# A change to a kernel

A Trainium2 kernel in raw Bass. Each change is traced through the code before it is run; then its result is given, and at the end why.

## The inputs

From the reference program:

~~~python
kernel_name = 'mk_gnn_preln_d2_gnn_r16_5e939a'
~~~

The reference program's inputs, by name, type and shape:

~~~text
x: float32 [6250, 256]
src: int32 [106250]
dst: int32 [106250]
edge_type_8: int32 [106250]
L0_gnn_W_rel: float32 [3, 8, 256, 256]
L0_gnn_W_root: float32 [3, 256, 256]
L0_gnn_bias: float32 [3, 256]
L1_gnn_Wv: float32 [256, 256]
L1_gnn_bv: float32 [256]
L1_gnn_wq: float32 [256]
L1_gnn_bq: float32 []
L1_gnn_wk: float32 [256]
L1_gnn_bk: float32 []
~~~

## The kernel

This version passes the check below. Parts that the changes do not touch are left out, as marked.

~~~python
import numpy as np
import concourse.bass as bass
from concourse import mybir
from contextlib import ExitStack
F32 = mybir.dt.float32
I32 = mybir.dt.int32
ALU = mybir.AluOpType
ACT = mybir.ActivationFunctionType
AX = mybir.AxisListType
P = 128
EPS = 1e-5
SLOPE = 0.2
FAR = 1e30
LEAST_MAX = -1e29
def gnn_program(nc, x, src, dst, etype, w_rel, w_root, bias, wv, bv, wq, bq, wk, bk, out):
    N, D = x.shape
    E = src.shape[0]
    L, R = w_rel.shape[0], w_rel.shape[1]
    K = D // P
    NT = (N + P - 1) // P
    LAST = N - (NT - 1) * P
    PAIRS = NT // 2
    assert NT % 2 == 1 and D == K * P and R % 2 == 0
    USES = [PAIRS + 1, PAIRS]
    MEAN = -(-E * P // N)
    CHUNK = 3
    CHUNKS = -(-(MEAN + P) // (P * CHUNK))
    assert CHUNKS % 2 == 0
    SLOTS = CHUNK * CHUNKS
    BLOCK = SLOTS * P
    MAXB = -(-E // BLOCK) + 1
    EROWS = 125
    ECOLS = E // EROWS
    assert E == EROWS * ECOLS
    PADROWS = -(-MAXB * BLOCK // (EROWS * ECOLS))
    EPAD = E * (1 + PADROWS)
    G16 = 16
    GCOLS = -(-E // (P * G16))
    NGROUPS = P * GCOLS
    TROWS = NT * P * R
    HROW = D + 4
    TW = R * D
    CW = CHUNK * P
    tables = [nc.dram_tensor(f"table{l}", (TROWS, D), F32, kind="Internal").ap() for l in range(L)]
    tables_by_node = [t.rearrange("(n r) d -> n (r d)", r=R) for t in tables]
    h_table = nc.dram_tensor("h_table", (NT * P, HROW), F32, kind="Internal").ap()
    code_dram = nc.dram_tensor("code_dram", (EPAD,), I32, kind="Internal").ap()
    dst_dram = nc.dram_tensor("dst_dram", (EPAD,), F32, kind="Internal").ap()
    ctx = ExitStack()
    with ctx:
        def sb(name, shape, dt=F32):
            return ctx.enter_context(nc.sbuf_tensor(name, shape, dt))
        def sem(name):
            return ctx.enter_context(nc.semaphore(name))
        def sems(name, n):
            return [sem(f"{name}{k}") for k in range(n)]
        root = sb("root", [P, NT, D])
        gathered = sb("gathered", [P, 2, SLOTS, HROW])
        masks = sb("masks", [P, 2, SLOTS, P])
        weights = sb("weights", [P, K, (R + 1) * D])
        stage = sb("stage", [P, 2, TW])
        code = sb("code", [P, NT + 1, SLOTS], I32)
        local = sb("local", [P, NT + 1, SLOTS])
        index = [sb(f"index{b}", [P, SLOTS], I32) for b in range(2)]
        x_tile = sb("x_tile", [P, 2, D])
        z = sb("z", [P, 2, D])
        xT = sb("xT", [P, 2, K, P])
        bias_row = sb("bias_row", [P, D])
        wv_sb = sb("wv_sb", [P, K, D])
        bv_row = sb("bv_row", [P, D])
        wq_row = sb("wq_row", [P, D])
        wk_row = sb("wk_row", [P, D])
        bqk = sb("bqk", [P, 2])
        h_row = sb("h_row", [P, 2, HROW])
        product = sb("product", [P, D])
        summed = sb("summed", [P, D])
        key = sb("key", [P, NT + 1])
        far_max = sb("far_max", [P, NT + 1])
        far_sum = sb("far_sum", [P, NT + 1])
        all_sum = sb("all_sum", [P, NT + 1])
        stats = sb("stats", [P, 6])
        mean_var = sb("mean_var", [P, 2])
        std = sb("std", [P, 1])
        rstd = sb("rstd", [P, 1])
        eps = sb("eps", [P, 1])
        chunk_max = sb("chunk_max", [P, CHUNKS])
        top = sb("top", [P, 1])
        neg_max = sb("neg_max", [P, 1])
        chunk_sum = sb("chunk_sum", [P, CHUNKS])
        denom = sb("denom", [P, 3])
        ident = sb("ident", [P, P])
        node_row = sb("node_row", [P, P])
        tile_base = sb("tile_base", [P, NT + 1])
        starts = sb("starts", [1, NT], I32)
        extra_blocks = sb("extra_blocks", [1, 1], I32)
        far_code = sb("far_code", [P, SLOTS], I32)
        far_dst = sb("far_dst", [P, SLOTS])
        far_local = sb("far_local", [P, SLOTS])
        scores = [weights[:, b, 0:SLOTS * P] for b in range(2)]
        attn = stage[:, :, :].rearrange("p b w -> p (b w)")[:, 0:SLOTS * P]
        prep = gathered[:, :, :, :].rearrange("p b s d -> p (b s d)")
        at = [0]
        def room(rows, cols, dt=F32):
            part = prep[0:rows, at[0]:at[0] + cols]
            at[0] += cols
            return part if dt == F32 else part.bitcast(dt)
        src_i, type_i, dst_i = (room(EROWS, ECOLS, I32) for _ in range(3))
        dst_f = room(EROWS, ECOLS)
        at[0] = 0
        groups = room(P, GCOLS * G16)
        least, most = room(P, GCOLS), room(P, GCOLS)
        from_end, from_start = room(P, GCOLS), room(P, GCOLS)
        last_node = room(P, NT)
        meets = room(P, NT * GCOLS).rearrange("p (t g) -> p t g", g=GCOLS)
        other = room(P, NT * GCOLS).rearrange("p (t g) -> p t g", g=GCOLS)
        ends, over_all = room(P, 2 * NT), room(P, 2 * NT)
        start_f, length, top_length = room(1, NT), room(1, NT), room(1, 1)
        block_edges, over = room(1, 64), room(1, 64)
        assert MAXB <= 64 and at[0] <= 2 * SLOTS * HROW
        BOUNDS_STEPS = 10
        SOME = 9
        BESIDE = 3
        CONSTS = 12
        sum_ps = [ctx.enter_context(nc.psum_tensor(f"sum_ps{b}", [P, 512], F32)) for b in range(2)]
        turn_ps = ctx.enter_context(nc.psum_tensor("turn_ps", [P, K, P], F32))
        NB = R // 2 + 1
        bank = [ctx.enter_context(nc.psum_tensor(f"bank{q}", [P, 512], F32)) for q in range(NB)]
        score_ps, attn_ps = bank[0:2], bank[2:4]
        consts_ready = sem("consts_ready")
        prep_step = sem("prep_step")
        prep_dma = sem("prep_dma")
        groups_loaded, numbers_ready = sem("groups_loaded"), sem("numbers_ready")
        bounds_step = sem("bounds_step")
        ends_reduced = sem("ends_reduced")
        starts_ready = sem("starts_ready")
        blocks_loaded = sem("blocks_loaded")
        blocks_local = sem("blocks_local")
        params_loaded = sem("params_loaded")
        weights_loaded = sem("weights_loaded")
        x_first, x_some, x_rest = sem("x_first"), sem("x_some"), sem("x_rest")
        x_loaded = sems("x_loaded", 2)
        stats_ready, mv_ready, rstd_ready = sem("stats_ready"), sem("mv_ready"), sem("rstd_ready")
        std_ready = sem("std_ready")
        z_ready = sems("z_ready", 2)
        turned = sems("turned", 2)
        xT_ready = sems("xT_ready", 2)
        transformed = sems("transformed", 2)
        evacuated = sems("evacuated", NB)
        stored = sems("stored", 2)
        index_ready = sems("index_ready", 2)
        arrived = [sems(f"arrived{b}_", CHUNKS) for b in range(2)]
        mask_ready = sems("mask_ready", 2)
        aggregated = [sems(f"aggregated{b}_", CHUNKS) for b in range(2)]
        summed_ready, residual_ready = sem("summed_ready"), sem("residual_ready")
        h_ready = sems("h_ready", 2)
        h_biased = sems("h_biased", 2)
        dot_ready = sem("dot_ready")
        qk_ready = sems("qk_ready", 2)
        h_stored = sems("h_stored", 2)
        code_shifted = sem("code_shifted")
        masked = sems("masked", 2)
        score_turned = sem("score_turned")
        scored = sems("scored", CHUNKS)
        leaked = sem("leaked")
        max_done = sem("max_done")
        top_ready = sem("top_ready")
        neg_max_ready = sem("neg_max_ready")
        exp_ready = sem("exp_ready")
        attn_turned = sems("attn_turned", CHUNKS)
        attn_ready = sems("attn_ready", CHUNKS)
        denom_step = sem("denom_step")
        out_ready = sems("out_ready", 2)
        out_stored = sems("out_stored", 2)
        far_loaded, far_index, far_arrived, far_localised = (
            sem("far_loaded"), sem("far_index"), sem("far_arrived"), sem("far_localised"))
        far_mask, far_aggregated, far_done = sem("far_mask"), sem("far_aggregated"), sem("far_done")
        f_loaded, f_index, f_arrived, f_localised = (
            sem("f_loaded"), sem("f_index"), sem("f_arrived"), sem("f_localised"))
        f_mask, f_masked, f_turned, f_scored, f_done = (
            sem("f_mask"), sem("f_masked"), sem("f_turned"), sem("f_scored"), sem("f_done"))
        f_top, f_neg, f_exp, f_inverse = sem("f_top"), sem("f_neg"), sem("f_exp"), sem("f_inverse")
        f_back, f_attn, f_aggregated = sem("f_back"), sem("f_attn"), sem("f_aggregated")
        f_sums, f_leaked = sem("f_sums"), sem("f_leaked")
        def settle(eng, *values):
            for value in values:
                if not isinstance(value, int):
                    eng.lower_val(value)
            eng.wait_ge(consts_ready, CONSTS)
        def over_tiles(eng, body):
            with eng.Fori(0, PAIRS) as j:
                body(2 * j, j, 0)
                body(2 * j + 1, j, 1)
            body(NT - 1, PAIRS, 0)
        def slot_columns(t, b, c):
            return t[:, b, CHUNK * c:CHUNK * (c + 1), :]
        def columns(t, c):
            return t[:, CW * c:CW * (c + 1)]
        loaded_extra = {}
        def load_extra_blocks(eng):
            eng.wait_ge(blocks_local, 1)
            loaded_extra[eng.engine] = eng.value_load(extra_blocks[0:1, 0:1], min_val=0, max_val=MAXB)
        def extra(eng):
            return loaded_extra[eng.engine]
        def further(eng, body):
            with eng.Fori(0, extra(eng)) as k:
                with eng.Fori(0, NT) as i:
                    body(k, i)
        def attention_phases(eng, body):
            n = extra(eng)
            with eng.Fori(0, NT) as i:
                body("max", -1, i, i, 0)
            further(eng, lambda k, i: body("max", k, i, (1 + k) * NT + i, 0))
            with eng.Fori(0, NT) as i:
                body("first sum", -1, i, (1 + n) * NT + i, i)
            further(eng, lambda k, i: body("sum", k, i, (2 + n + k) * NT + i, (1 + k) * NT + i))
            further(eng, lambda k, i: body("apply", k, i, (2 + n + n + k) * NT + i, (1 + n + k) * NT + i))
        block = ctx.enter_context(nc.Block())
        @block.gpsimd
        def _(pool):
            pool.iota(node_row[:, :], [[1, P]], base=0, channel_multiplier=0,
                      allow_small_or_imprecise_dtypes=True).then_inc(consts_ready, 1)
            pool.iota(tile_base[:, :], [[P, NT + 1]], base=0, channel_multiplier=0,
                      allow_small_or_imprecise_dtypes=True).then_inc(consts_ready, 1)
            pool.memset(ident[:, :], 0.0).then_inc(prep_step, 1)
            steps = [1]
            def step(instruction):
                steps[0] += 1
                instruction.then_inc(prep_step, 1)
                pool.wait_ge(prep_step, steps[0])
            pool.wait_ge(prep_step, 1)
            pool.affine_select(out=ident[:, :], in_=ident[:, :], compare_op=ALU.not_equal, fill=1.0, base=0,
                               pattern=[[-1, P]], channel_multiplier=1).then_inc(consts_ready, 1)
            pool.memset(far_max[:, :], LEAST_MAX).then_inc(consts_ready, 1)
            pool.memset(far_sum[:, :], 1e-30).then_inc(consts_ready, 1)
            pool.memset(eps[:, :], EPS).then_inc(consts_ready, 1)
            pool.memset(all_sum[:, :], 1e-30).then_inc(consts_ready, 1)
            pool.memset(root[:, NT - 1, :], 0.0).then_inc(consts_ready, 1)
            pool.memset(h_row[:, :, :], 0.0).then_inc(consts_ready, 1)
            pool.memset(code[:, NT, :], 0).then_inc(consts_ready, 1)
            pool.memset(local[:, NT, :], 0.0).then_inc(consts_ready, 1)
            pool.memset(index[1][:, :], 0).then_inc(consts_ready, 1)
            for to, of in ((src_i, src), (type_i, etype), (dst_i, dst)):
                pool.dma_start(to, of.rearrange("(p c) -> p c", p=EROWS)).then_inc(prep_dma, 16)
            pool.wait_ge(prep_dma, 48)
            step(pool.tensor_copy(dst_f, dst_i))
            step(pool.tensor_scalar(src_i, src_i, float(R), None, ALU.mult))
            step(pool.tensor_tensor(src_i, src_i, type_i, ALU.add))
            pool.dma_start(dst_dram[0:E].rearrange("(p c) -> p c", p=EROWS), dst_f).then_inc(prep_dma, 16)
            pool.dma_start(code_dram[0:E].rearrange("(p c) -> p c", p=EROWS), src_i).then_inc(prep_dma, 16)
            step(pool.memset(type_i, 0))
            step(pool.memset(dst_i.bitcast(F32), 1e6))
# ... lines 252 to 268 left out
            with pool.Fori(0, NT) as i:
                start = pool.value_load(starts[0:1, bass.ds(i, 1)], min_val=0, max_val=E)
                pool.dma_start(code[:, i, :], code_dram[bass.ds(start, BLOCK)].rearrange("(p s) -> p s", p=P)
                               ).then_inc(blocks_loaded, 16)
                pool.dma_start(local[:, i, :], dst_dram[bass.ds(start, BLOCK)].rearrange("(p s) -> p s", p=P)
                               ).then_inc(blocks_loaded, 16)
            pool.wait_ge(blocks_loaded, 32 * NT)
            pool.tensor_tensor(local[:, 0:NT, :], local[:, 0:NT, :],
                               tile_base[:, 0:NT].unsqueeze(2).to_broadcast([P, NT, SLOTS]), ALU.subtract
                               ).then_inc(blocks_local, 1)
            load_extra_blocks(pool)
            def gather_tile(l, j, b, table, width):
                use = l * USES[b] + j
                settle(pool, l * (PAIRS + 1) + j + 1, use)
                pool.wait_ge(index_ready[b], l * (PAIRS + 1) + j + 1)
                for c in range(CHUNKS):
                    settle(pool, use)
                    pool.wait_ge(aggregated[b][c], use)
                    for s in range(CHUNK * c, CHUNK * (c + 1)):
                        pool.indirect_dma_start(
                            gathered[:, b, s, 0:width], None, table,
                            bass.IndirectOffsetOnAxis(ap=index[b][:, s:s + 1], axis=0)).then_inc(arrived[b][c], 16)
            def gather_pass(l, table, width):
                over_tiles(pool, lambda i, j, b: gather_tile(l, j, b, table, width))
            def wait_tables(l):
                settle(pool, *(16 * USES[b] * (l + 1) for b in range(2)))
                for b in range(2):
                    pool.wait_ge(stored[b], 16 * USES[b] * (l + 1))
            def far_gather(x_done, wait_index, arrives, table, width):
                settle(pool, x_done + 1)
                pool.wait_ge(wait_index, x_done + 1)
                for s in range(SLOTS):
                    pool.indirect_dma_start(
                        gathered[:, 0, s, 0:width], None, table,
                        bass.IndirectOffsetOnAxis(ap=index[0][:, s:s + 1], axis=0)).then_inc(arrives, 16)
            def conv_layer(l):
                wait_tables(l)
                nb = extra(pool)
                with pool.If(nb > 0):
                    further(pool, lambda k, i: far_gather((l * nb + k) * NT + i, far_index, far_arrived,
                                                          tables[l], D))
                    pool.wait_ge(far_done, (l + 1) * nb * NT)
                gather_pass(l, tables[l], D)
            for l in range(L):
                conv_layer(l)
            for b in range(2):
                pool.wait_ge(h_stored[b], 16 * USES[b])
            nb = extra(pool)
            with pool.If(nb > 0):
# ... lines 318 to 322 left out
        def _(sp):
            def load_weights(l):
                for k in range(K):
                    sp.dma_start(weights[:, k, 0:R * D].rearrange("p (r e) -> p r e", r=R),
                                 w_rel[l, :, k * P:(k + 1) * P, :].rearrange("r p e -> p r e")
                                 ).then_inc(weights_loaded, 16)
                    sp.dma_start(weights[:, k, R * D:(R + 1) * D], w_root[l, k * P:(k + 1) * P, :]
                                 ).then_inc(weights_loaded, 16)
                sp.dma_start(bias_row[:, :], bias[l:l + 1, :].to_broadcast([P, D])).then_inc(weights_loaded, 16)
            def load_x(i, use, b, last=False):
                rows = LAST if last else P
                sp.wait_ge(z_ready[b], use)
                base = (NT - 1) * P if last else i * P
                sp.dma_start(x_tile[0:rows, b, :], x[bass.ds(base, rows), :]).then_inc(x_loaded[b], 16)
            def store_table(l, i, use, b):
                for q in range(R // 2):
                    sp.wait_ge(evacuated[q], NT * l + i + 1)
                sp.dma_start(tables_by_node[l][bass.ds(i * P, P), :], stage[:, b, :]
                             ).then_inc(stored[b], 16)
            def load_start(first, end, arrives):
                sp.dma_start(root[:, first:end, :], x[first * P:end * P, :].rearrange("(n p) d -> p n d", p=P)
                             ).then_inc(arrives, 16)
# ... lines 345 to 350 left out
            for row, of in ((bv_row, bv), (wq_row, wq), (wk_row, wk)):
                sp.dma_start(row[:, :], of.unsqueeze(0).to_broadcast([P, D])).then_inc(params_loaded, 16)
            for k, of in enumerate((bq, bk)):
                sp.dma_start(bqk[:, k:k + 1], of.unsqueeze(0).to_broadcast([P, 1])).then_inc(params_loaded, 16)
            for k in range(K):
                sp.dma_start(wv_sb[:, k, :], wv[k * P:(k + 1) * P, :]).then_inc(params_loaded, 16)
# ... lines 357 to 359 left out
            def far_load(number, i, k, done, loads):
                sp.wait_ge(done, number)
                start = sp.value_load(starts[0:1, bass.ds(i, 1)], min_val=0, max_val=E)
                at = start + (k + 1) * BLOCK
                sp.dma_start(far_code[:, :], code_dram[bass.ds(at, BLOCK)].rearrange("(p s) -> p s", p=P)
                             ).then_inc(loads, 16)
                sp.dma_start(far_dst[:, :], dst_dram[bass.ds(at, BLOCK)].rearrange("(p s) -> p s", p=P)
                             ).then_inc(loads, 16)
            def far_conv(l):
                with sp.If(nb > 0):
                    further(sp, lambda k, i: far_load((l * nb + k) * NT + i, i, k, far_done, far_loaded))
            for l in range(L - 1):
# ... lines 372 to 374 left out
                far_conv(l)
                over_tiles(sp, lambda i, j, b: store_table(l + 1, i, (l + 1) * USES[b] + j, b))
            far_conv(L - 1)
            def layer_norm_tile(i, j, b, last=False):
                load_x(i, L * USES[b] + j, b, last)
            def store_h(i, j, b):
                sp.wait_ge(qk_ready[b], 2 * (j + 1))
                sp.dma_start(h_table[bass.ds(i * P, P), :], h_row[:, b, :]).then_inc(h_stored[b], 16)
# ... lines 383 to 395 left out
            def store_out(i, j, b, last=False):
                sp.wait_ge(out_ready[b], j + 1)
                rows = LAST if last else P
                base = (NT - 1) * P if last else i * P
                sp.dma_start(out[bass.ds(base, rows), :], z[0:rows, b, :]).then_inc(out_stored[b], 16)
# ... lines 401 to 404 left out
            for b in range(2):
                sp.wait_ge(out_stored[b], 16 * USES[b])
        @block.vector
        def _(dve):
            dve.wait_ge(consts_ready, CONSTS)
            def statistics(of, t):
                nc.vector.bn_stats(stats[:, :], of).then_inc(stats_ready, 1)
                settle(dve, t + 1)
                dve.wait_ge(stats_ready, t + 1)
                nc.vector.bn_aggr(mean_var[:, :], stats[:, :]).then_inc(mv_ready, 1)
                dve.wait_ge(std_ready, t + 1)
                nc.vector.reciprocal(rstd[:, :], std[:, :]).then_inc(rstd_ready, 1)
                dve.wait_ge(mv_ready, t + 1)
                dve.wait_ge(rstd_ready, t + 1)
            def normalise(of, use, b):
                dve.wait_ge(turned[b], use)
                nc.vector.tensor_scalar(z[:, b, :], of, mean_var[:, 0:1], rstd[:, 0:1], ALU.subtract, ALU.mult
                                        ).then_inc(z_ready[b], 1)
            def evacuate(i, use, b):
                q = R // 2 - 1
                dve.wait_ge(transformed[b], NB * use + q + 1)
                dve.wait_ge(stored[b], 16 * use)
                nc.vector.tensor_copy(stage[:, b, 512 * q:512 * (q + 1)], bank[q][:, :]).then_inc(evacuated[q], 1)
                dve.wait_ge(transformed[b], NB * use + NB)
                nc.vector.tensor_tensor(root[:, i, :], bank[NB - 1][:, 0:D], bias_row[:, :], ALU.add
                                        ).then_inc(evacuated[NB - 1], 1)
            def first_norm(i, j, b):
                statistics(root[:, i, :], i)
                normalise(root[:, i, :], j, b)
            bounds = [0]
            def step(instruction):
                bounds[0] += 1
                instruction.then_inc(bounds_step, 1)
                dve.wait_ge(bounds_step, bounds[0])
            full_g = [P, NT, GCOLS]
            def per_group(a):
                return a.unsqueeze(1).to_broadcast(full_g)
            def per_tile(a):
                return a.unsqueeze(2).to_broadcast(full_g)
            def group_ranges():
                dve.wait_ge(groups_loaded, 16)
                dve.wait_ge(numbers_ready, 1)
                grouped = groups.rearrange("p (g e) -> p g e", e=G16)
                step(nc.vector.tensor_reduce(least, grouped, AX.X, ALU.min))
                step(nc.vector.tensor_reduce(most, grouped, AX.X, ALU.max))
                step(nc.vector.tensor_scalar(last_node, tile_base[:, 0:NT], float(P - 1), None, ALU.add))
            def reach_start():
                step(nc.vector.tensor_tensor(meets, per_group(most), per_tile(tile_base[:, 0:NT]), ALU.is_ge))
                step(nc.vector.tensor_tensor(other, per_group(least), per_tile(last_node), ALU.is_le))
            def both():
                step(nc.vector.tensor_tensor(meets, meets, other, ALU.mult))
            def end_of(k, number):
                step(nc.vector.tensor_tensor(other, meets, per_group(number), ALU.mult))
                step(nc.vector.tensor_reduce(ends[:, k * NT:(k + 1) * NT], other, AX.X, ALU.max))
            def block_starts():
# ... lines 460 to 467 left out
                step(nc.vector.tensor_reduce(top_length, length, AX.X, ALU.max))
                step(nc.vector.tensor_tensor(over, block_edges, top_length.to_broadcast([1, 64]), ALU.is_lt))
                step(nc.vector.tensor_reduce(top_length, over, AX.X, ALU.add))
                nc.vector.tensor_copy(extra_blocks[:, :], top_length).then_inc(starts_ready, 1)
            def before_layers(first, end):
                with dve.Fori(first, end) as j:
                    first_norm(2 * j + 1, j, 1)
                    evacuate(2 * j, j, 0)
                    first_norm(2 * j + 2, j + 1, 0)
                    evacuate(2 * j + 1, j, 1)
# ... lines 478 to 484 left out
            dve.wait_ge(x_rest, 32)
            for k, part in enumerate(parts):
                part()
                before_layers(4 + 2 * k, 6 + 2 * k)
            before_layers(4 + 2 * len(parts), PAIRS)
# ... lines 490 to 493 left out
            def list_rows(i, b):
                nc.vector.tensor_copy(index[b][:, :], code[:, i, :]).then_inc(index_ready[b], 1)
            def build_mask(i, b, compare):
                nc.vector.tensor_tensor(masks[:, b, :, :], node_row[:, :].unsqueeze(1).to_broadcast(full),
                                        local[:, i, :].unsqueeze(2).to_broadcast(full), compare
                                        ).then_inc(mask_ready[b], 1)
            def far_conv_block(number, i):
                dve.wait_ge(far_loaded, 32 * (number + 1))
# ... lines 502 to 504 left out
                dve.wait_ge(far_localised, number + 1)
                nc.vector.tensor_tensor(masks[:, 0, :, :], node_row[:, :].unsqueeze(1).to_broadcast(full),
                                        far_local[:, :].unsqueeze(2).to_broadcast(full), ALU.is_equal
                                        ).then_inc(far_mask, 1)
                dve.wait_ge(far_aggregated, number + 1)
# ... lines 510 to 512 left out
            def conv_head(l):
                settle(dve, NT * (l + 1))
                dve.wait_ge(evacuated[NB - 1], NT * (l + 1))
                with dve.If(nb > 0):
                    further(dve, lambda k, i: far_conv_block((l * nb + k) * NT + i, i))
                list_rows(0, 0)
                list_rows(1, 1)
                build_mask(0, 0, ALU.is_equal)
            def conv_tile(l, i, j, b, last):
                use = l * USES[b] + j
                if not last:
                    build_mask(i + 1, 1 - b, ALU.is_equal)
                dve.wait_ge(aggregated[b][CHUNKS - 1], use + 1)
                if not last:
                    list_rows(i + 2, b)
            def to_next_layer(l, i, j, b, last=False):
                conv_tile(l, i, j, b, last)
                use = (l + 1) * USES[b] + j
                dve.wait_ge(turned[b], use)
                nc.vector.tensor_tensor(z[:, b, :], sum_ps[b][:, 0:D], root[:, i, :], ALU.add
                                        ).then_inc(z_ready[b], 1)
                evacuate(i, use, b)
# ... lines 535 to 542 left out
            conv_head(L - 1)
            dve.wait_ge(params_loaded, 16 * (5 + K))
            def to_attention(i, j, b, last=False):
                conv_tile(L - 1, i, j, b, last)
                nc.vector.tensor_tensor(summed[:, :], sum_ps[b][:, 0:D], root[:, i, :], ALU.add
                                        ).then_inc(summed_ready, 1)
                dve.wait_ge(summed_ready, i + 1)
                dve.wait_ge(x_loaded[b], 16 * (j + 1))
                nc.vector.scalar_tensor_tensor(root[:, i, :], summed[:, :], 0.0, x_tile[:, b, :], ALU.max, ALU.add
                                               ).then_inc(residual_ready, 1)
                settle(dve, i + 1)
                dve.wait_ge(residual_ready, i + 1)
                statistics(root[:, i, :], NT + i)
                normalise(root[:, i, :], L * USES[b] + j, b)
                dve.wait_ge(h_ready[b], j + 1)
                dve.wait_ge(h_stored[b], 16 * j)
                nc.vector.tensor_tensor(h_row[:, b, 0:D], bank[b][:, 0:D], bv_row[:, :], ALU.add
                                        ).then_inc(h_biased[b], 1)
                dve.wait_ge(h_biased[b], j + 1)
                for k, row in enumerate((wq_row, wk_row)):
                    nc.vector.scalar_tensor_tensor(product[:, :], h_row[:, b, 0:D], 1.0, row[:, :], ALU.mult, ALU.mult,
                                                   accum_out=denom[:, k:k + 1]).then_inc(dot_ready, 1)
                    dve.wait_ge(dot_ready, 2 * i + k + 1)
                nc.vector.tensor_scalar(h_row[:, b, D:D + 1], denom[:, 0:1], bqk[:, 0:1], None, ALU.add
                                        ).then_inc(qk_ready[b], 1)
                nc.vector.tensor_scalar(key[:, bass.ds(i, 1)], denom[:, 1:2], bqk[:, 1:2], None, ALU.add
                                        ).then_inc(qk_ready[b], 1)
            with dve.Fori(0, PAIRS) as j:
                to_attention(2 * j, j, 0)
                to_attention(2 * j + 1, j, 1)
            to_attention(NT - 1, PAIRS, 0, last=True)
            for b in range(2):
                dve.wait_ge(turned[b], (L + 1) * USES[b])
            nc.vector.tensor_scalar(code[:, :, :], code[:, :, :], R.bit_length() - 1, None, ALU.arith_shift_right
                                    ).then_inc(code_shifted, 1)
            dve.wait_ge(code_shifted, 1)
            def lower_others(b, s0, s1):
                return nc.vector.scalar_tensor_tensor(
                    masks[:, b, s0:s1, :], masks[:, b, s0:s1, :], -FAR,
                    gathered[:, b, s0:s1, D:D + 1].to_broadcast([P, s1 - s0, P]), ALU.mult, ALU.add)
            def leaky(part):
                return nc.vector.scalar_tensor_tensor(part, part, SLOPE, part, ALU.mult, ALU.max)
            def far_attention_block(phase, k, i, number, passed):
                dve.wait_ge(f_loaded, 32 * (number + 1))
                nc.vector.tensor_scalar(index[0][:, :], far_code[:, :], R.bit_length() - 1, None,
                                        ALU.arith_shift_right).then_inc(f_index, 1)
                nc.vector.tensor_scalar(far_local[:, :], far_dst[:, :], tile_base[:, bass.ds(i, 1)], None, ALU.subtract
                                        ).then_inc(f_localised, 1)
                dve.wait_ge(f_localised, number + 1)
                nc.vector.tensor_tensor(masks[:, 0, :, :], node_row[:, :].unsqueeze(1).to_broadcast(full),
                                        far_local[:, :].unsqueeze(2).to_broadcast(full), ALU.not_equal
                                        ).then_inc(f_mask, 1)
                dve.wait_ge(f_mask, number + 1)
                dve.wait_ge(f_arrived, 16 * SLOTS * (number + 1))
                lower_others(0, 0, SLOTS).then_inc(f_masked, 1)
                dve.wait_ge(f_scored, CHUNKS * (number + 1))
                leaky(scores[0]).then_inc(f_leaked, 1)
                dve.wait_ge(f_leaked, number + 1)
                if phase == "max":
                    nc.vector.tensor_reduce(top[:, :], scores[0], AX.X, ALU.max).then_inc(f_top, 1)
                    dve.wait_ge(f_top, number + 1)
                    nc.vector.tensor_tensor(far_max[:, bass.ds(i, 1)], top[:, :], far_max[:, bass.ds(i, 1)], ALU.max
                                            ).then_inc(f_done, 1)
                    dve.wait_ge(f_done, number + 1)
                    return
                nc.vector.tensor_scalar(neg_max[:, :], far_max[:, bass.ds(i, 1)], -1.0, None, ALU.mult).then_inc(f_neg, 1)
                if phase in ("first sum", "sum"):
                    dve.wait_ge(f_exp, passed + 1)
                    if phase == "sum":
                        nc.vector.tensor_tensor(far_sum[:, bass.ds(i, 1)], chunk_sum[:, 0:1], far_sum[:, bass.ds(i, 1)], ALU.add
                                                ).then_inc(f_sums, 1)
                        dve.wait_ge(f_sums, k * NT + i + 1)
                    nc.vector.tensor_tensor(all_sum[:, bass.ds(i, 1)], chunk_sum[:, 0:1], all_sum[:, bass.ds(i, 1)], ALU.add
                                            ).then_inc(f_done, 1)
                    dve.wait_ge(f_done, number + 1)
                    return
                applied = k * NT + i
                nc.vector.reciprocal(denom[:, 2:3], all_sum[:, bass.ds(i, 1)]).then_inc(f_inverse, 1)
                for c in range(CHUNKS):
                    dve.wait_ge(f_back, CHUNKS * applied + c + 1)
                    nc.vector.tensor_copy(columns(attn, c), attn_ps[c % 2][:, 0:CW]).then_inc(f_attn, 1)
                dve.wait_ge(f_inverse, applied + 1)
                dve.wait_ge(f_aggregated, applied + 1)
                nc.vector.scalar_tensor_tensor(root[:, i, :], sum_ps[0][:, 0:D], denom[:, 2:3], root[:, i, :],
                                               ALU.mult, ALU.add).then_inc(f_done, 1)
                dve.wait_ge(f_done, number + 1)
            with dve.If(nb > 0):
                attention_phases(dve, far_attention_block)
            list_rows(0, 0)
            list_rows(1, 1)
            build_mask(0, 0, ALU.not_equal)
            build_mask(1, 1, ALU.not_equal)
            def score_chunk(i, j, b, c):
                dve.wait_ge(arrived[b][c], 16 * CHUNK * (L * USES[b] + j + 1))
                lower_others(b, CHUNK * c, CHUNK * (c + 1)).then_inc(masked[b], 1)
            def leaky_chunk(i, b, c):
                dve.wait_ge(scored[c], i + 1)
                leaky(columns(scores[b], c)).then_inc(leaked, 1)
            def max_chunk(i, b, c):
                dve.wait_ge(leaked, CHUNKS * i + c + 1)
                nc.vector.tensor_reduce(chunk_max[:, c:c + 1], columns(scores[b], c), AX.X, ALU.max
                                        ).then_inc(max_done, 1)
            def score_steps(i, j, b, first, end):
                for c in range(first, end):
                    if c < CHUNKS:
                        score_chunk(i, j, b, c)
                    if 1 <= c <= CHUNKS:
                        leaky_chunk(i, b, c - 1)
                    if c >= 2:
                        max_chunk(i, b, c - 2)
            def tile_max(i):
                dve.wait_ge(max_done, CHUNKS * (i + 1))
                nc.vector.tensor_reduce(top[:, :], chunk_max[:, :], AX.X, ALU.max).then_inc(top_ready, 1)
                dve.wait_ge(top_ready, i + 1)
                nc.vector.tensor_scalar(neg_max[:, :], top[:, :], far_max[:, bass.ds(i, 1)], -1.0, ALU.max, ALU.mult
                                        ).then_inc(neg_max_ready, 1)
            def finish(i, j, b):
                use = L * USES[b] + j
                dve.wait_ge(exp_ready, CHUNKS * (i + 1))
                nc.vector.tensor_reduce(denom[:, 0:1], chunk_sum[:, :], AX.X, ALU.add).then_inc(denom_step, 1)
                dve.wait_ge(denom_step, 3 * i + 1)
                nc.vector.tensor_scalar(denom[:, 1:2], denom[:, 0:1], far_sum[:, bass.ds(i, 1)], None, ALU.add
                                        ).then_inc(denom_step, 1)
                dve.wait_ge(denom_step, 3 * i + 2)
                nc.vector.reciprocal(denom[:, 2:3], denom[:, 1:2]).then_inc(denom_step, 1)
                dve.wait_ge(denom_step, 3 * i + 3)
                dve.wait_ge(aggregated[b][CHUNKS - 1], use + 1)
                dve.wait_ge(out_stored[b], 16 * j)
                nc.vector.scalar_tensor_tensor(z[:, b, :], sum_ps[b][:, 0:D], denom[:, 2:3], root[:, i, :],
                                               ALU.mult, ALU.add).then_inc(out_ready[b], 1)
            def attend(i, j, b):
                next_j = j if b == 0 else j + 1
                list_rows(i + 2, b)
                dve.wait_ge(mask_ready[1 - b], L * USES[1 - b] + next_j + 1)
                score_steps(i + 1, next_j, 1 - b, 0, BESIDE + 1)
                build_mask(i + 2, b, ALU.not_equal)
                finish(i, j, b)
                score_steps(i + 1, next_j, 1 - b, BESIDE + 1, CHUNKS + 2)
                tile_max(i + 1)
            dve.wait_ge(mask_ready[0], L * USES[0] + 1)
            score_steps(0, 0, 0, 0, CHUNKS + 2)
            tile_max(0)
            with dve.Fori(0, PAIRS) as j:
                attend(2 * j, j, 0)
                attend(2 * j + 1, j, 1)
            finish(NT - 1, PAIRS, 0)
        @block.scalar
        def _(act):
            def relu_turned(use, b, freed, count):
                act.wait_ge(turned[b], use + 1)
                act.wait_ge(freed, count)
                nc.scalar.activation(xT[:, b, :, :], turn_ps[:, :, :], ACT.Relu).then_inc(xT_ready[b], 1)
            def evacuate(use, b):
                for q in range(R // 2 - 1):
                    act.wait_ge(transformed[b], NB * use + q + 1)
                    if q == 0:
                        act.wait_ge(stored[b], 16 * use)
                    nc.scalar.copy(stage[:, b, 512 * q:512 * (q + 1)], bank[q][:, :]).then_inc(evacuated[q], 1)
            def deviation(t):
                act.wait_ge(mv_ready, t + 1)
                nc.scalar.activation(std[:, :], mean_var[:, 1:2], ACT.Sqrt, bias=eps[:, 0:1]).then_inc(std_ready, 1)
            act.wait_ge(consts_ready, CONSTS)
            deviation(0)
            relu_turned(0, 0, transformed[0], 0)
            with act.Fori(0, PAIRS) as j:
                deviation(2 * j + 1)
                evacuate(j, 0)
                relu_turned(j, 1, transformed[1], NB * j)
                deviation(2 * j + 2)
                evacuate(j, 1)
                relu_turned(j + 1, 0, transformed[0], NB * (j + 1))
            evacuate(PAIRS, 0)
            def to_next_layer(l, j, b):
                use = (l + 1) * USES[b] + j
                relu_turned(use, b, transformed[b], NB * use)
                evacuate(use, b)
            for l in range(L - 1):
                over_tiles(act, lambda i, j, b: to_next_layer(l, j, b))
            def to_attention(i, j, b):
                deviation(NT + i)
                relu_turned(L * USES[b] + j, b, h_ready[b], j)
            over_tiles(act, to_attention)
            for b in range(2):
                act.wait_ge(qk_ready[b], 2 * USES[b])
            load_extra_blocks(act)
            nb = extra(act)
            def add_key(c, i, b):
                return nc.scalar.activation(columns(scores[b], c), score_ps[c % 2][:, 0:CW], ACT.Identity,
                                            bias=key[:, bass.ds(i, 1)])
            def far_attention_block(phase, k, i, number, passed):
                for c in range(CHUNKS):
                    settle(act, CHUNKS * number + c + 1)
                    act.wait_ge(f_turned, CHUNKS * number + c + 1)
                    add_key(c, i, 0).then_inc(f_scored, 1)
                if phase != "max":
                    act.wait_ge(f_neg, passed + 1)
                    act.wait_ge(f_scored, CHUNKS * (number + 1))
                    nc.scalar.activation(scores[0], scores[0], ACT.Exp, bias=neg_max[:, 0:1],
                                         accum_out=chunk_sum[:, 0:1]).then_inc(f_exp, 1)
            with act.If(nb > 0):
                attention_phases(act, far_attention_block)
            def score_chunk(i, b, c):
                settle(act, CHUNKS * i + c + 1)
                act.wait_ge(score_turned, CHUNKS * i + c + 1)
                add_key(c, i, b).then_inc(scored[c], 1)
            def exponentials(b, c):
                nc.scalar.activation(columns(scores[b], c), columns(scores[b], c), ACT.Exp, bias=neg_max[:, 0:1],
                                     accum_out=chunk_sum[:, c:c + 1]).then_inc(exp_ready, 1)
            def copy_weights(i, c):
                act.wait_ge(attn_turned[c], i + 1)
                nc.scalar.copy(columns(attn, c), attn_ps[c % 2][:, 0:CW]).then_inc(attn_ready[c], 1)
            def attend(i, b, last=False):
                act.wait_ge(neg_max_ready, i + 1)
                for c in range(CHUNKS + 2):
                    if c < CHUNKS:
                        exponentials(b, c)
                    if c >= 2:
                        copy_weights(i, c - 2)
                        if c - 2 >= BESIDE and not last:
                            score_chunk(i + 1, 1 - b, c - 2 - BESIDE)
                if not last:
                    for c in range(CHUNKS - BESIDE, CHUNKS):
                        score_chunk(i + 1, 1 - b, c)
            for c in range(CHUNKS):
                score_chunk(0, 0, c)
            with act.Fori(0, PAIRS) as j:
                attend(2 * j, 0)
                attend(2 * j + 1, 1)
            attend(NT - 1, 0, last=True)
        @block.tensor
        def _(pe):
            pe.wait_ge(consts_ready, CONSTS)
            def turn(use, b):
                pe.wait_ge(z_ready[b], use + 1)
                for k in range(K):
                    last = nc.tensor.transpose(turn_ps[:, k, :], z[:, b, k * P:(k + 1) * P], ident[:, :])
                last.then_inc(turned[b], 1)
            def transform(step, use, b, banks):
                if banks[0] == 0:
                    pe.wait_ge(xT_ready[b], use + 1)
                for q in banks:
                    pe.wait_ge(evacuated[q], step)
                    width = min(512, (R + 1) * D - 512 * q)
                    for k in range(K):
                        last = nc.tensor.matmul(bank[q][:, 0:width], xT[:, b, k, :],
                                                weights[:, k, 512 * q:512 * q + width],
                                                start=(k == 0), stop=(k == K - 1))
                    last.then_inc(transformed[b], 1)
            AHEAD = list(range(NB - 2))
            REST = list(range(NB - 2, NB))
# ... lines 793 to 804 left out
            def add_slots(b, lhs, slots, first, last_slot):
                for s in slots:
                    m = nc.tensor.matmul(sum_ps[b][:, 0:D], lhs(s), gathered[:, b, s, 0:D],
                                         start=(s == first), stop=(s == last_slot))
                return m
            def far_conv_block(number):
                pe.wait_ge(far_arrived, 16 * SLOTS * (number + 1))
                pe.wait_ge(far_mask, number + 1)
                add_slots(0, lambda s: masks[:, 0, s, :], range(SLOTS), 0, SLOTS - 1).then_inc(far_aggregated, 1)
            def far_conv(l):
                with pe.If(nb > 0):
                    further(pe, lambda k, i: far_conv_block((l * nb + k) * NT + i))
            def sum_tile(use, b):
                pe.wait_ge(mask_ready[b], use + 1)
                for c in range(CHUNKS):
                    pe.wait_ge(arrived[b][c], 16 * CHUNK * (use + 1))
                    add_slots(b, lambda s: masks[:, b, s, :], range(CHUNK * c, CHUNK * (c + 1)), 0, SLOTS - 1
                              ).then_inc(aggregated[b][c], 1)
            def to_next_layer(l, i, j, b):
                sum_tile(l * USES[b] + j, b)
                use = (l + 1) * USES[b] + j
                turn(use, b)
                transform((l + 1) * NT + i, use, b, AHEAD + REST)
# ... lines 828 to 834 left out
            def to_attention(i, j, b):
                sum_tile((L - 1) * USES[b] + j, b)
                use = L * USES[b] + j
                turn(use, b)
                pe.wait_ge(xT_ready[b], use + 1)
                pe.wait_ge(h_biased[b], j)
                for k in range(K):
                    last = nc.tensor.matmul(bank[b][:, 0:D], xT[:, b, k, :], wv_sb[:, k, :],
                                            start=(k == 0), stop=(k == K - 1))
                last.then_inc(h_ready[b], 1)
            over_tiles(pe, to_attention)
            def turn_scores(b, c):
                for s in range(CHUNK):
                    last = nc.tensor.transpose(score_ps[c % 2][:, s * P:(s + 1) * P], masks[:, b, CHUNK * c + s, :],
                                               ident[:, :])
                return last
            def turn_back(b, c):
                for s in range(CHUNK):
                    at = CW * c + s * P
                    last = nc.tensor.transpose(attn_ps[c % 2][:, s * P:(s + 1) * P], scores[b][:, at:at + P],
                                               ident[:, :])
                return last
            def attn_slot(s):
                return attn[:, s * P:(s + 1) * P]
# ... lines 859 to 871 left out
            for b in range(2):
                pe.wait_ge(h_biased[b], USES[b])
            with pe.If(nb > 0):
                attention_phases(pe, far_attention_block)
            def score_chunk(i, j, b, c):
                pe.wait_ge(masked[b], CHUNKS * j + c + 1)
                pe.wait_ge(scored[(c - 2) % CHUNKS], i + 1 if c >= 2 else i)
                turn_scores(b, c).then_inc(score_turned, 1)
            def add_chunk(i, b, c):
                pe.wait_ge(attn_ready[c], i + 1)
                add_slots(b, attn_slot, range(CHUNK * c, CHUNK * (c + 1)), 0, SLOTS - 1).then_inc(aggregated[b][c], 1)
            def attend(i, j, b, last=False):
                next_j = j if b == 0 else j + 1
                pe.wait_ge(out_ready[b], j)
                for c in range(CHUNKS + 1):
                    if c < CHUNKS:
                        pe.wait_ge(exp_ready, CHUNKS * i + c + 1)
                        pe.wait_ge(attn_ready[(c - 2) % CHUNKS], i + 1 if c >= 2 else i)
                        turn_back(b, c).then_inc(attn_turned[c], 1)
                    if c:
                        add_chunk(i, b, c - 1)
                    if BESIDE <= c < CHUNKS and not last:
                        score_chunk(i + 1, next_j, 1 - b, c - BESIDE)
                if not last:
                    for c in range(CHUNKS - BESIDE, CHUNKS):
                        score_chunk(i + 1, next_j, 1 - b, c)
            for c in range(CHUNKS):
                score_chunk(0, 0, 0, c)
# ... lines 900 to 903 left out
_INS = ['x', 'src', 'dst', 'edge_type_8', 'L0_gnn_W_rel', 'L0_gnn_W_root', 'L0_gnn_bias', 'L1_gnn_Wv', 'L1_gnn_bv',
        'L1_gnn_wq', 'L1_gnn_bq', 'L1_gnn_wk', 'L1_gnn_bk']
def kernel(**inputs):
# ... lines 907 to 910 left out
    for name in _INS:
        a = np.ascontiguousarray(inputs[name])
        arrays[f"in_{name}_dram"] = a
        args.append(nc.dram_tensor(f"in_{name}_dram", a.shape, mybir.dt.from_np(a.dtype), kind="ExternalInput").ap())
    args.append(nc.dram_tensor("out_0_dram", inputs['x'].shape, F32, kind="ExternalOutput").ap())
# ... lines 916 to 919 left out
~~~

## The check

Each version is built for the chip and then run in the instruction-level simulator with its race detector on. The run must end, and the outputs must be finite and agree with the reference within bounds. A version can fail by a data race, a semaphore race, a deadlock, NaN or inf, wrong values, a read of memory that it has not written, or a refusal by the build. The simulator fills memory that was never written with NaN and refuses most reads of bytes that still belong to an earlier tile.

## Change 1, to the kernel above

~~~diff
--- before.py
+++ after.py
@@ -119,7 +119,8 @@
         assert MAXB <= 64 and at[0] <= 2 * SLOTS * HROW
         BOUNDS_STEPS = 10
         SOME = 9
-        BESIDE = 3
+        BESIDE = 2
+        MIDDLE = 5
         CONSTS = 12
         sum_ps = [ctx.enter_context(nc.psum_tensor(f"sum_ps{b}", [P, 512], F32)) for b in range(2)]
         turn_ps = ctx.enter_context(nc.psum_tensor("turn_ps", [P, K, P], F32))
@@ -158,6 +159,7 @@
         qk_ready = sems("qk_ready", 2)
         h_stored = sems("h_stored", 2)
         code_shifted = sem("code_shifted")
+        others_ready = sems("others_ready", 2)
         masked = sems("masked", 2)
         score_turned = sem("score_turned")
         scored = sems("scored", CHUNKS)
@@ -630,9 +632,14 @@
                 attention_phases(dve, far_attention_block)
             list_rows(0, 0)
             list_rows(1, 1)
-            build_mask(0, 0, ALU.not_equal)
-            build_mask(1, 1, ALU.not_equal)
+            def build_chunk(i, b, c):
+                part = slice(CHUNK * c, CHUNK * (c + 1))
+                shape = [P, CHUNK, P]
+                nc.vector.tensor_tensor(masks[:, b, part, :], node_row[:, :].unsqueeze(1).to_broadcast(shape),
+                                        local[:, i, part].unsqueeze(2).to_broadcast(shape), ALU.not_equal
+                                        ).then_inc(others_ready[b], 1)
             def score_chunk(i, j, b, c):
+                dve.wait_ge(others_ready[b], CHUNKS * j + c + 1)
                 dve.wait_ge(arrived[b][c], 16 * CHUNK * (L * USES[b] + j + 1))
                 lower_others(b, CHUNK * c, CHUNK * (c + 1)).then_inc(masked[b], 1)
             def leaky_chunk(i, b, c):
@@ -646,18 +653,19 @@
                 for c in range(first, end):
                     if c < CHUNKS:
                         score_chunk(i, j, b, c)
-                    if 1 <= c <= CHUNKS:
-                        leaky_chunk(i, b, c - 1)
-                    if c >= 2:
-                        max_chunk(i, b, c - 2)
+                    if 2 <= c < CHUNKS + 2:
+                        leaky_chunk(i, b, c - 2)
+                    if c >= 3:
+                        max_chunk(i, b, c - 3)
+                    if 2 <= c < CHUNKS + 2:
+                        build_chunk(i + 1, 1 - b, c - 2)
             def tile_max(i):
                 dve.wait_ge(max_done, CHUNKS * (i + 1))
                 nc.vector.tensor_reduce(top[:, :], chunk_max[:, :], AX.X, ALU.max).then_inc(top_ready, 1)
                 dve.wait_ge(top_ready, i + 1)
                 nc.vector.tensor_scalar(neg_max[:, :], top[:, :], far_max[:, bass.ds(i, 1)], -1.0, ALU.max, ALU.mult
                                         ).then_inc(neg_max_ready, 1)
-            def finish(i, j, b):
-                use = L * USES[b] + j
+            def denominator(i):
                 dve.wait_ge(exp_ready, CHUNKS * (i + 1))
                 nc.vector.tensor_reduce(denom[:, 0:1], chunk_sum[:, :], AX.X, ALU.add).then_inc(denom_step, 1)
                 dve.wait_ge(denom_step, 3 * i + 1)
@@ -665,26 +673,28 @@
                                         ).then_inc(denom_step, 1)
                 dve.wait_ge(denom_step, 3 * i + 2)
                 nc.vector.reciprocal(denom[:, 2:3], denom[:, 1:2]).then_inc(denom_step, 1)
+            def finish(i, j, b):
                 dve.wait_ge(denom_step, 3 * i + 3)
-                dve.wait_ge(aggregated[b][CHUNKS - 1], use + 1)
+                dve.wait_ge(aggregated[b][CHUNKS - 1], L * USES[b] + j + 1)
                 dve.wait_ge(out_stored[b], 16 * j)
                 nc.vector.scalar_tensor_tensor(z[:, b, :], sum_ps[b][:, 0:D], denom[:, 2:3], root[:, i, :],
                                                ALU.mult, ALU.add).then_inc(out_ready[b], 1)
             def attend(i, j, b):
                 next_j = j if b == 0 else j + 1
                 list_rows(i + 2, b)
-                dve.wait_ge(mask_ready[1 - b], L * USES[1 - b] + next_j + 1)
-                score_steps(i + 1, next_j, 1 - b, 0, BESIDE + 1)
-                build_mask(i + 2, b, ALU.not_equal)
+                score_steps(i + 1, next_j, 1 - b, 0, MIDDLE)
+                denominator(i)
+                score_steps(i + 1, next_j, 1 - b, MIDDLE, CHUNKS + 3)
+                tile_max(i + 1)
                 finish(i, j, b)
-                score_steps(i + 1, next_j, 1 - b, BESIDE + 1, CHUNKS + 2)
-                tile_max(i + 1)
-            dve.wait_ge(mask_ready[0], L * USES[0] + 1)
-            score_steps(0, 0, 0, 0, CHUNKS + 2)
+            for c in range(CHUNKS):
+                build_chunk(0, 0, c)
+            score_steps(0, 0, 0, 0, CHUNKS + 3)
             tile_max(0)
             with dve.Fori(0, PAIRS) as j:
                 attend(2 * j, j, 0)
                 attend(2 * j + 1, j, 1)
+            denominator(NT - 1)
             finish(NT - 1, PAIRS, 0)
         @block.scalar
         def _(act):
~~~

### Trace

1. Hunks in order.
- Constants: `BESIDE` goes from 3 to 2, and `MIDDLE = 5` is new. This moves the places of `score_chunk` in the ACT and PE `attend`.
- Semaphores: `others_ready` is added, one per buffer b.
- Vector masks: two `build_mask` calls (incrementing `mask_ready`) become `build_chunk`, which writes `masks[:, b, 3c:3c+3, :]`. `score_chunk` gains a wait on `others_ready[b]`.
- `score_steps`: leaky lag 1→2, max lag 2→3, plus `build_chunk(i + 1, 1 - b, c - 2)`.
- `finish` is split into `denominator` and `finish`. In `attend`, `tile_max(i + 1)` now precedes `finish(i)`, and the `mask_ready` waits go.

2. Sizes. `bank[q]` is copied to 512 columns of a stage row of width R*D with R/2 banks, so 2D = 512, D = 256, K = 2. PSUM has 8 banks: two `sum_ps`, one `turn_ps`, NB = R/2+1. The even R with four named bank slices is R = 8 (NB = 5) at most. `scores` takes `0:SLOTS * P` of (R+1)*D = 2304 columns, so SLOTS ≤ 18 and CHUNKS ≤ 6, even. The name `r16` is read as about 16 edges per node, and the printed shapes give 17: MEAN = 2176, CHUNKS = ceil(2304/384) = 6. The traces below use 6.

3. `score_steps` ranges. Calls cover c = 0..4 and 5..8 (`CHUNKS + 3` = 9). `score_chunk` runs for 0..5. Leaky has `2 <= c < 8`, chunks 0..5. Max has c = 3..8, chunks 0..5. Build has c = 2..7, chunks 0..5. Each chunk appears once, so `leaked` and `max_done` still gain 6 per tile, as `CHUNKS * (i + 1)` needs.

4. Are the `others_ready` counts right? Tile 0 is built before `score_steps(0, ...)`: `others_ready[0]` = 6, with waits 1..6. That call builds tile 1 into buffer 1: `others_ready[1]` = 6. `attend(0, 0, 0)` scores tile 1 with j = 0 (waits 1..6) and builds tile 2 in buffer 0, reaching 12. `attend(1, 0, 1)` scores tile 2 with next_j = 1, waits 7..12. A middle trip j = 10: tile 21 waits 61..66, after eleven builds in buffer 1, which is 66. The last `attend` (i = NT-2) builds tile NT into buffer 1, reading `local[:, NT, part]`, written by `pool.memset(local[:, NT, :], 0.0)`. Nobody scores it. Only the Vector engine increments these semaphores, so no other increment can meet the wait.

5. Can `build_chunk(i+2, b, c)` overwrite a mask that TensorE still reads? The readers of tile i's `masks[:, b]` are `lower_others` and `turn_scores`. The Vector engine has already passed `dve.wait_ge(scored[c], i + 1)` for every chunk of tile i. ScalarE increments that after `act.wait_ge(score_turned, CHUNKS * i + c + 1)`, which TensorE increments on the transposes themselves. The chain is complete. For tiles 0 and 1 the earlier readers are the convolution sums, covered by the `aggregated[b][CHUNKS - 1]` wait in `conv_tile`; the printed `f_scored` wait covers the far blocks on buffer 0. TensorE's side of `far_attention_block` is left out and is not guessed at.

6. Read-after-write on the Vector engine itself: the Trainium skill's VectorE page says that the drain does not make a same-engine read of a fresh result safe. `lower_others` reads the built mask after `dve.wait_ge(others_ready[b], CHUNKS * j + c + 1)`, and `max_chunk` follows its `leaked` wait. `finish` keeps `denom_step >= 3 * i + 3` before reading `denom[:, 2:3]`.

7. Does a removed `mask_ready` increment strand anyone? Printed waits are in `sum_tile` (convolution only) and the two deleted ones. TensorE's attention scoring waits on `masked[b]`, still 6 per tile.

8. Deadlock, tile i with 6 chunks. Vector steps 0..4 mask chunks 0..4 and require `scored[0..2]`. ScalarE: iteration 4 does exp 4, copy 2, score 0; iteration 5 does exp 5, copy 3, score 1; iterations 6 and 7 do copies 4, 5 and scores 2, 3; then 4, 5. TensorE: iteration c does turn_back c, add c-1, score c-2, for c = 2..5; iteration 6 adds chunk 5; then scores 4, 5.
ScalarE iteration 4 needs turn_back 2 and score turn 0, both in TensorE iteration 2. That iteration needs copies up to 1, in ScalarE iteration 3. TensorE score 2 (iteration 4) needs `scored[0]` from ScalarE iteration 4. All dependencies point backwards. `denominator(i)` needs exp 5, which stands behind score 0 only, whose mask exists. The mask of chunk 5 comes after `denominator` and is used only in TensorE's tail. No cycle.

9. Does moving `finish(i)` behind `tile_max(i+1)` close a loop? `tile_max(i+1)` needs all scores of tile i+1, so TensorE's whole `attend(i)`; that starts on `pe.wait_ge(out_ready[b], j)`, the finish of tile i-2, in an earlier trip. No loop. The gather for tile i+1 needs `aggregated[1 - b]` of tile i-1, also earlier.

10. The move removes an order: ScalarE may now begin tile i+1 before the Vector engine has reached `finish(i)`. What did that order protect?
- `attn` is a single buffer. `copy_weights(i+1, c)` waits on `attn_turned[c] >= i + 2`, from a transpose that TensorE issues after all of `add_chunk(i, ...)`. The skill's TensorE page states that matmuls start and complete in program order, so those reads are over.
- `chunk_sum`: `denominator(i)` reads it and waits `denom_step >= 3 * i + 1` before `tile_max(i+1)` can raise `neg_max_ready`, which gates the next exponentials.
- `neg_max` is rewritten after the `exp_ready` wait in `denominator(i)`.
- `sum_ps[b]`: tile i+1 uses the other bank, and tile i+2 waits for `out_ready[b]`.
- `denom[:, 2:3]` is rewritten by `denominator(i+1)`, behind `finish(i)` on the in-order Vector queue and many completed waits later.

11. `scores[1 - b]` and PSUM. ScalarE writes tile i+1 scores after its own `copy_weights(i-1, c)` waits on every turn-back of tile i-1. `score_ps` and `attn_ps` keep their two-ahead waits in TensorE: `(c - 2) % CHUNKS` with i for c < 2. Those waits do not depend on `BESIDE`.

12. `index[b]`: `list_rows(i + 2, b)` still follows the `arrived[b][c]` waits of tile i. `local[:, i, part]` and the broadcast [P, 3, P] are SBUF fp32 operands like the full-width form. The tail calls `denominator(NT - 1)` then `finish`, reaching `denom_step` 3*NT.

13. Weighing: no fault was found. The riskiest new access is ScalarE's overwrite of `attn` without the former wait by way of `finish`; it is closed by `act.wait_ge(attn_turned[c], i + 1)` with TensorE's completion order. A small doubt remains over left-out lines and over register use from more run-time wait values. The forecast is that the version passes.

Verdict before the run: it passes the check (chance of passing: 88 in 100).

### Result

The version passed the check.

## Why change 1 passed

A near version deadlocked:

~~~text
DeadlockException: Deadlock detected!
simulate(): machine quiescent with 6 timeline(s) still parked — deadlock:
  Core 0: PE waits for DVE, DVE waits for PE.
  The program has branches, so an instruction said to be still to come may never run.
  Core 0: PE is stuck at I-5896 (EventSemaphore, just before kernel.py:848): masked1 (Sem177) is 3 and must be >= 4. DVE I-3823 (TensorScalarPtr, kernel.py:580) adds 1 on each pass of its loop, and DVE is stuck in that loop at I-3866; 5 more instructions would add to it.
[cut]
~~~

From that version to this one (the hunks that bear on the fault; 3 others are left out):

~~~diff
--- before.py
+++ after.py
@@ -121,4 +121,5 @@
         SOME = 9
         BESIDE = 2
+        MIDDLE = 5
         CONSTS = 12
         sum_ps = [ctx.enter_context(nc.psum_tensor(f"sum_ps{b}", [P, 512], F32)) for b in range(2)]
@@ -657,6 +666,5 @@
                 nc.vector.tensor_scalar(neg_max[:, :], top[:, :], far_max[:, bass.ds(i, 1)], -1.0, ALU.max, ALU.mult
                                         ).then_inc(neg_max_ready, 1)
-            def finish(i, j, b):
-                use = L * USES[b] + j
+            def denominator(i):
                 dve.wait_ge(exp_ready, CHUNKS * (i + 1))
                 nc.vector.tensor_reduce(denom[:, 0:1], chunk_sum[:, :], AX.X, ALU.add).then_inc(denom_step, 1)
@@ -666,6 +674,7 @@
                 dve.wait_ge(denom_step, 3 * i + 2)
                 nc.vector.reciprocal(denom[:, 2:3], denom[:, 1:2]).then_inc(denom_step, 1)
+            def finish(i, j, b):
                 dve.wait_ge(denom_step, 3 * i + 3)
-                dve.wait_ge(aggregated[b][CHUNKS - 1], use + 1)
+                dve.wait_ge(aggregated[b][CHUNKS - 1], L * USES[b] + j + 1)
                 dve.wait_ge(out_stored[b], 16 * j)
                 nc.vector.scalar_tensor_tensor(z[:, b, :], sum_ps[b][:, 0:D], denom[:, 2:3], root[:, i, :],
@@ -674,16 +683,17 @@
                 next_j = j if b == 0 else j + 1
                 list_rows(i + 2, b)
-                dve.wait_ge(mask_ready[1 - b], L * USES[1 - b] + next_j + 1)
-                score_steps(i + 1, next_j, 1 - b, 0, BESIDE + 1)
-                build_mask(i + 2, b, ALU.not_equal)
+                score_steps(i + 1, next_j, 1 - b, 0, MIDDLE)
+                denominator(i)
+                score_steps(i + 1, next_j, 1 - b, MIDDLE, CHUNKS + 3)
+                tile_max(i + 1)
                 finish(i, j, b)
-                score_steps(i + 1, next_j, 1 - b, BESIDE + 1, CHUNKS + 2)
-                tile_max(i + 1)
-            dve.wait_ge(mask_ready[0], L * USES[0] + 1)
-            score_steps(0, 0, 0, 0, CHUNKS + 2)
+            for c in range(CHUNKS):
+                build_chunk(0, 0, c)
+            score_steps(0, 0, 0, 0, CHUNKS + 3)
             tile_max(0)
             with dve.Fori(0, PAIRS) as j:
                 attend(2 * j, j, 0)
                 attend(2 * j + 1, j, 1)
+            denominator(NT - 1)
             finish(NT - 1, PAIRS, 0)
         @block.scalar
~~~

The easiest place to break was the distance between masked chunks and TensorE's scoring. The code fixes the cycle. With `BESIDE = 2` and six chunks, TensorE's loop runs `score_chunk(i + 1, next_j, 1 - b, c - BESIDE)` for c = 2..5, so it needs chunks 0..3 masked before c = 6 reaches `add_chunk(i, b, 5)`.

The near version called `score_steps(i + 1, next_j, 1 - b, 0, BESIDE + 1)`, masking only chunks 0..2, then `finish(i, j, b)`, whose `aggregated[b][CHUNKS - 1]` wait needs that last `add_chunk`. The message shows the first half: `masked1 (Sem177) is 3 and must be >= 4`. It does not name the Vector wait at I-3866; `aggregated` in `finish` is the likely one.

The passing change breaks the cycle in `attend`. `score_steps(i + 1, next_j, 1 - b, 0, MIDDLE)` masks five chunks; between the two halves stands only `denominator(i)`, which needs `exp_ready`, not aggregation. `finish(i, j, b)` comes after all six masks and `tile_max(i + 1)`.

The kernel before the change had the same early `finish`. There `BESIDE = 3` protected it: four chunks masked, while TensorE's loop needed only chunks 0..2.

On a chip. No chip run of this version is shown, and a pass in the simulator leaves that open.

The trace in hindsight. The forecast was right. Step 8 decided it: it sets TensorE's in-loop scores against the masks made before `denominator(i)` and finds chunk 5 used only in the tail; step 9 clears the moved `finish`. Step 13 ranks the `attn` overwrite as riskiest, whereas the near run broke on the mask distance that step 8 had closed. Step 2 read about 16 edges per node from the name and took 17 from the shapes to get six chunks. The near message supports six: in-loop chunk 3 was demanded, which four chunks would not do, and the count is even and at most six by the `weights` width. The pass settles the doubt about registers and left-out lines for the simulator and build only.

To carry over. When a lookahead such as `BESIDE` changes, count how many items the producer makes before its next blocking wait, and how many the consumer demands before it can meet that wait.
